# Finer-grained software pipelining of the combine phase: four-deep eT buffering, split high and low products, delayed tails, logits overlapped with the last expert products

A Trainium2 kernel in raw Bass, reviewed for correctness before it was run.

## The reference

~~~python
import numpy as np
import jax
import jax.numpy as jnp
def _softmax(x, axis=-1):
    return jax.nn.softmax(x, axis=axis)
def _gelu(x):
    return jax.nn.gelu(x, approximate=True)
def _silu(x):
    return jax.nn.silu(x)
def _sigmoid(x):
    return jax.nn.sigmoid(x)
def _layernorm(x, axis=-1, eps=1e-05):
    m = jnp.mean(x, axis=axis, keepdims=True)
    v = jnp.var(x, axis=axis, keepdims=True)
    return (x - m) / jnp.sqrt(v + eps)
def _scatter_add(tgt, idx, src, axis=0):
    return tgt.at[idx].add(src)
def _segment_sum(src, seg, n):
    return jax.ops.segment_sum(src, seg, n)
kernel_name = 'mk_sandwich_d1_jaxref_r4_2db92d'
def setup_inputs(seed: int=0):
    np.random.seed(seed)
    _w = jnp.asarray
    def _L0_attn_setup():
        import jax, jax.numpy as jnp
        import numpy as np
        DIM = 256
        EPS = 1e-05
        def _layernorm(x, w, b):
            mu = jnp.mean(x, axis=-1, keepdims=True)
            var = jnp.mean(jnp.square(x - mu), axis=-1, keepdims=True)
            return (x - mu) * jax.lax.rsqrt(var + EPS) * w + b
        key = jax.random.key(seed)
        ks = jax.random.split(key, 7)
        C = DIM
        x = jax.random.normal(ks[0], (4, 1024, C), dtype=jnp.float32)
        norm_w = jnp.ones((C,), dtype=jnp.float32)
        norm_b = jnp.zeros((C,), dtype=jnp.float32)
        s = 1.0 / np.sqrt(C)
        qkv_w = jax.random.uniform(ks[1], (3 * C, C), dtype=jnp.float32, minval=-s, maxval=s)
        qkv_b = jax.random.uniform(ks[2], (3 * C,), dtype=jnp.float32, minval=-s, maxval=s)
        proj_w = jax.random.uniform(ks[3], (C, C), dtype=jnp.float32, minval=-s, maxval=s)
        proj_b = jax.random.uniform(ks[4], (C,), dtype=jnp.float32, minval=-s, maxval=s)
        return {'x': x, 'norm_w': norm_w, 'norm_b': norm_b, 'qkv_w': qkv_w, 'qkv_b': qkv_b, 'proj_w': proj_w, 'proj_b': proj_b}
    _L0_attn_in = _L0_attn_setup()
    def _L0_ffn_setup():
        import jax, jax.numpy as jnp
        import numpy as np
        B, M, D = (4, 512, 256)
        N, P = (64, 32)
        key = jax.random.key(seed)
        k1, k2, k3, k4 = jax.random.split(key, 4)
        x = jax.random.normal(k1, (B, M, D), dtype=jnp.float32)
        phi = jax.random.normal(k2, (D, N, P), dtype=jnp.float32) * (1.0 / np.sqrt(D))
        W = jax.random.normal(k3, (N, D, D), dtype=jnp.float32) * (1.0 / np.sqrt(D))
        b = jax.random.normal(k4, (N, D), dtype=jnp.float32) * 0.01
        return {'x': x, 'phi': phi, 'W': W, 'b': b}
    _L0_ffn_in = _L0_ffn_setup()
    _d = {'L0_attn_x': _L0_attn_in['x'], 'L0_attn_norm_w': _L0_attn_in['norm_w'], 'L0_attn_norm_b': _L0_attn_in['norm_b'], 'L0_attn_qkv_w': _L0_attn_in['qkv_w'], 'L0_attn_qkv_b': _L0_attn_in['qkv_b'], 'L0_attn_proj_w': _L0_attn_in['proj_w'], 'L0_attn_proj_b': _L0_attn_in['proj_b'], 'L0_ffn_phi': _L0_ffn_in['phi'], 'L0_ffn_W': _L0_ffn_in['W'], 'L0_ffn_b': _L0_ffn_in['b']}
    _x0 = _d['L0_attn_x']
    _d['L0_attn_x'] = jax.random.normal(jax.random.fold_in(jax.random.key(seed), 1), (2, 2048, 256), dtype=_x0.dtype)
    del _x0
    return _d
def reference(L0_attn_x, L0_attn_norm_w, L0_attn_norm_b, L0_attn_qkv_w, L0_attn_qkv_b, L0_attn_proj_w, L0_attn_proj_b, L0_ffn_phi, L0_ffn_W, L0_ffn_b):
    def _L0_attn_ref(x, norm_w, norm_b, qkv_w, qkv_b, proj_w, proj_b):
        import jax, jax.numpy as jnp
        import numpy as np
        DIM = 256
        EPS = 1e-05
        def _layernorm(x, w, b):
            mu = jnp.mean(x, axis=-1, keepdims=True)
            var = jnp.mean(jnp.square(x - mu), axis=-1, keepdims=True)
            return (x - mu) * jax.lax.rsqrt(var + EPS) * w + b
        B, T, C = x.shape
        residual = x
        h = _layernorm(x, norm_w, norm_b)
        qkv = jnp.einsum('btc,oc->bto', h, qkv_w) + qkv_b
        q, k, v = (qkv[..., :C], qkv[..., C:2 * C], qkv[..., 2 * C:])
        attn = jnp.einsum('btc,bsc->bts', q, k) / jnp.sqrt(jnp.float32(C))
        o = jnp.einsum('bts,bsc->btc', attn, v)
        o = jnp.einsum('btc,oc->bto', o, proj_w) + proj_b
        return residual + o
    def _L0_ffn_ref(x, phi, W, b):
        import jax, jax.numpy as jnp
        import numpy as np
        B, M, D = (4, 512, 256)
        N, P = (64, 32)
        logits = jnp.einsum('bmd,dnp->bmnp', x, phi)
        dispatch = jax.nn.softmax(logits, axis=0)
        bsz, m, n, p = logits.shape
        combine = jax.nn.softmax(logits.reshape(bsz, m, n * p), axis=-1).reshape(bsz, m, n, p)
        slots = jnp.einsum('bmd,bmnp->bnpd', x, dispatch)
        y = jnp.einsum('bnpd,nde->bnpe', slots, W) + b[None, :, None, :]
        out = jnp.einsum('bnpd,bmnp->bmd', y, combine)
        return out
    x = L0_attn_x
    x = x + _layernorm(_L0_attn_ref(_layernorm(x, axis=-1), L0_attn_norm_w, L0_attn_norm_b, L0_attn_qkv_w, L0_attn_qkv_b, L0_attn_proj_w, L0_attn_proj_b), axis=-1)
    x = x + _layernorm(_L0_ffn_ref(_layernorm(x, axis=-1), L0_ffn_phi, L0_ffn_W, L0_ffn_b), axis=-1)
    return x
_drawn_inputs = setup_inputs
def setup_inputs(seed=0):
    import zlib
    import numpy as np
    out = dict(_drawn_inputs(seed))
    spreads = {'L0_attn_norm_w': (1.0, 0.2), 'L0_attn_norm_b': (0.0, 0.1)}
    factors = {'L0_attn_proj_b': 8.0, 'L0_ffn_b': 8.0}
    for name, (base, spread) in spreads.items():
        noise = np.random.default_rng([zlib.crc32(name.encode()), seed]).standard_normal(out[name].shape)
        drawn = base * np.exp(spread * noise) if base else spread * noise
        out[name] = jnp.asarray(drawn.astype(out[name].dtype))
    for name, factor in factors.items():
        out[name] = (out[name] * factor).astype(out[name].dtype)
    return out
~~~

## The kernel before

This version passed the check below.

Parts that the change does not touch are left out, as marked.

~~~python
import math
from contextlib import ExitStack
import concourse.bass as bass
from concourse import mybir
F32 = mybir.dt.float32
F16 = mybir.dt.float16
I32 = mybir.dt.int32
ALU = mybir.AluOpType
ACT = mybir.ActivationFunctionType
AX_X = mybir.AxisListType.X
P = 128
EPS = 1e-5
X_SCALE = 2.0 ** 10
S_SCALE = 2.0 ** 12
E_LOG = 14 * math.log(2.0)
TOP_EXP = 13
class Arena:
    def __init__(self, tensor, words):
        self.tensor, self.words, self.at = tensor, words, 0
    def take(self, words, dtype=F32, rows=P):
        assert self.at + words <= self.words, (self.at, words, self.words)
        view = self.tensor[0:rows, self.at:self.at + words]
        self.at += words
        return view if dtype == F32 else view.bitcast(dtype)
PASSED = []
# ... lines 26 to 28 left out
class Count:
# ... lines 30 to 37 left out
    def wait_apart(self):
        wait_apart(self.eng, self.sem, self.base + self.n)
    def enter(self, i, per):
        self.outer = (self.base, self.n, per)
        self.base, self.n = self.base + self.n + i * per, 0
# ... lines 43 to 46 left out
def build(nc, x, norm_w, norm_b, qkv_w, qkv_b, proj_wT, proj_b, phi, ffn_w, ffn_bT, out):
    B, T, C = x.shape
    N, D, _ = ffn_w.shape
    NP = phi.shape[1] * phi.shape[2]
    Q = phi.shape[2]
    NJ = T // P
    K = C // P
    KS = 3 * K
    NB = NP // 512
    NT = NP // P
    TB = 512 // P
    EP = P // Q
    GJ = 4
    NG = NJ // GJ
# ... lines 61 to 65 left out
    d_dram = nc.dram_tensor("logit_difference", [NJ, P, NP], F32, kind="Internal").ap()
    with ExitStack() as ctx:
        def sb(name, shape, dt=F32):
            return ctx.enter_context(nc.sbuf_tensor(name, shape, dt))
        def sem(name):
            return ctx.enter_context(nc.semaphore(name))
        xres = sb("xres", [P, B, NJ, C])
        phs = sb("phs", [P, 2, K, NP], F16)
        xT1 = sb("xT1", [P, 2, K, T], F16)
        ident = sb("ident", [P, P])
        ones = sb("ones", [1, P])
# ... lines 77 to 87 left out
        r_2 = sb("r_2", [P, 4096 + 2048 + 512])
        xdT = r_xdT[:, :].bitcast(F16).rearrange("p (h k t) -> p h k t", h=2, k=K)
        x3n = r_xn[:, :].bitcast(F16).rearrange("p (b j h c) -> p b j h c", b=B, j=NJ, h=2)
        yhl = r_xn[:, :].bitcast(F16).rearrange("p (b t h c) -> p b t h c", b=B, t=NT, h=2)
        yf = r_y[:, :].rearrange("p (b t c) -> p b t c", b=B, t=NT)
        a = Arena(r_xn, B * NJ * C)
# ... lines 94 to 99 left out
        G = a.take(K * (C + 1)).rearrange("p (k c) -> p k c", k=K)
# ... lines 101 to 108 left out
        U = a.take(K * C).rearrange("p (k c) -> p k c", k=K)
        S_sb = a.take(B * K * (C + 1)).rearrange("p (b k c) -> p b k c", b=B, k=K)
        R = a.take(B * K * C).rearrange("p (b k c) -> p b k c", b=B, k=K)
# ... lines 112 to 114 left out
        x3f = a.take(GJ * B * C).rearrange("p (j b c) -> p j b c", j=GJ, b=B)
        a = Arena(r_2, 6656)
        Wt = a.take(4096).rearrange("p (w n k e) -> p w n k e", w=2, n=EP, k=K)
        xT = a.take(1024).rearrange("p (w c) -> p w c", w=2)
        xd = a.take(GJ * C).rearrange("p (j c) -> p j c", j=GJ)
        xbuf = sb("xbuf", [P, 4, C + 1])
        a = Arena(r_1, 6144)
        sF = a.take(2048).rearrange("p (w s n) -> p w s n", w=2, s=B)
        shl = a.take(2048, F16).rearrange("p (w h s n) -> p w h s n", w=2, h=2, s=B)
        dS = a.take(1024).rearrange("p (w n) -> p w n", w=2)
        a = Arena(r_2, 6656)
        a.take(4096)
        slT = a.take(2048).rearrange("p (k n b q) -> p k n b q", k=K, n=TB * EP, b=B)
        yT = a.take(512).rearrange("p (e b n) -> p e b n", e=K, b=B)
        a = Arena(r_1, 6144)
        E1, E0, l0 = a.take(2048), a.take(2048), a.take(2048)
        dB = r_xdT[:, 0:2048]
        a = Arena(r_2, 6656)
        eT = a.take(1024, F16).rearrange("p (w h m) -> p w h m", w=2, h=2)
        a = Arena(r_y, B * NT * C)
        c1 = a.take(512).rearrange("p (w c) -> p w c", w=2)
        u = a.take(512).rearrange("p (w c) -> p w c", w=2)
        fo = a.take(512).rearrange("p (w c) -> p w c", w=2)
        fz = a.take(512).rearrange("p (w c) -> p w c", w=2)
        sm = Arena(small, 384)
        bcol, qbc = sm.take(KS), sm.take(KS)
        mv = sm.take(16).rearrange("p (i s) -> p i s", s=2)
        mvx = sm.take(64).rearrange("p (b j s) -> p b j s", b=B, j=NJ)
        rx = sm.take(64).rearrange("p (s b j) -> p s b j", s=2, b=B)
        ve = sm.take(16)
        rr = sm.take(8)
        nm = sm.take(8)
        pm = sm.take(2)
        gm = sm.take(2)
        sg = sm.take(2)
        isg = sm.take(2)
        kap = sm.take(2)
# ... lines 152 to 158 left out
        psL = ctx.enter_context(nc.psum_tensor("psL", [P, 2048], F32))
        bk = [ctx.enter_context(nc.psum_tensor(f"bk{i}", [P, 512], F32)) for i in range(4)]
# ... lines 161 to 188 left out
        yTp_done, yT_ready, yN_done, yN_evac = sem("yTp_done"), sem("yT_ready"), sem("yN_done"), sem("yN_evac")
        yh_ready, yl_ready = sem("yh_ready"), sem("yl_ready")
        l_done, m1_ready, m0_ready, E1_ready, E0_ready = (
            sem("l_done"), sem("m1_ready"), sem("m0_ready"), sem("E1_ready"), sem("E0_ready"))
        eT_done, eTh_ready, eTl_ready, comb_done = (
            sem("eT_done"), sem("eTh_ready"), sem("eTl_ready"), sem("comb_done"))
        c1_ready, u_ready, fin_ready = sem("c1_ready"), sem("u_ready"), sem("fin_ready")
        dB_loaded = sem("dB_loaded")
        out_stored = [sem(f"out_stored{i}") for i in range(2)]
        N_PAR = 8
        block = ctx.enter_context(nc.Block())
        @block.sync
        def _(sp):
# ... lines 202 to 230 left out
            def store(b, j, fin):
                wait_apart(sp, fin_ready, fin + 2)
                w = 1 - b
                sp.dma_start(out_v[:, b, bass.ds(j, 1), :].rearrange("p j c -> p (j c)"),
# ... lines 235 to 245 left out
        def _(pool):
# ... lines 247 to 275 left out
            with pool.Fori(0, NG) as g:
# ... lines 277 to 308 left out
                pool.wait_ge(x3_ready, g + 1)
                nc.gpsimd.tensor_tensor(xd, x3f[:, :, 0, :], x3f[:, :, 1, :], ALU.subtract).then_inc(xd_ready, 1)
                own.leave(NG)
            pool.wait_ge(gmax_in, 2)
            nc.gpsimd.partition_all_reduce(gm[:, 1:2], pm[:, 1:2], P, bass.bass_isa.ReduceOp.max).then_inc(gmax_out, 1)
            pool.wait_ge(gmax_in, 3)
            def finish(b, j, seq, n):
                w = 1 - b
                t = tl[:, w, :]
                pool.wait_ge(u_ready, seq + 3)
                own.add(nc.gpsimd.tensor_tensor(t[:, 0:1], zz[:, w, bass.ds(j, 1), 0], zz[:, w, bass.ds(j, 1), 1], ALU.add))
                own.wait()
# ... lines 321 to 338 left out
                nc.gpsimd.tensor_tensor(fo[:, w, :], fz[:, w, :],
                                        xres[:, b, bass.ds(j, 1), :].rearrange("p j c -> p (j c)"),
                                        ALU.add).then_inc(fin_ready, 1)
            finish(1, 0, 0, 0)
            with pool.Fori(1, NJ) as j:
# ... lines 344 to 349 left out
        def _(act):
# ... lines 351 to 354 left out
            act.dma_start(bT[:, :, :], ffn_bT.rearrange("(k p) n -> p k n", p=P)).then_inc(par_loaded, 16)
            act.sem_inc(hT_evac, 2)
            act.sem_inc(d_copied, 2)
            def copy(o, i, scale=1.0):
                return nc.scalar.activation(o, i, ACT.Copy, scale=scale)
            act.wait_ge(wprod_done, 1)
            copy(G[:, 0, :], bk[0][:, 0:C + 1]).then_inc(wprod_evac, 1)
            copy(G[:, 1, :], bk[1][:, 0:C + 1]).then_inc(wprod_evac, 1)
            copy(U, bk[2][:, :].rearrange("p (k c) -> p k c", k=K)).then_inc(wprod_evac, 1)
            copy(g_row, bk[3][0:1, 0:C + 1]).then_inc(wprod_evac, 1)
            copy(u_row, psL[0:1, 1536:1536 + C]).then_inc(wprod_evac, 1)
            for b in range(B):
                act.wait_ge(xh_used, NJ * (b + 1))
                for k in range(K):
                    copy(S_sb[:, b, k, :], psL[:, (b * K + k) * 512:(b * K + k) * 512 + C + 1]).then_inc(S_evac, 1)
            act.wait_ge(crow_done, 1)
            copy(c_row, bk[3][0:1, :]).then_inc(crow_evac, 1)
            act.wait_ge(R_done, 1)
            for b in range(B):
                copy(R[:, b], bk[b][:, :].rearrange("p (k c) -> p k c", k=K)).then_inc(R_evac, 1)
            copy(r_row, bk[2][0:1, :]).then_inc(R_evac, 1)
            act.wait_ge(A_done, 1)
            for b in range(B):
                copy(A_sb[:, b], psL[:, b * 512:(b + 1) * 512].rearrange("p (k c) -> p k c", k=K),
                     scale=1.0 / math.sqrt(C)).then_inc(A_evac, 1)
            act.wait_ge(abc_done, 1)
            copy(abc[:, :, :], psL[:, 1024:1536].rearrange("p (b c) -> p b c", b=B)).then_inc(abc_ready, 1)
            with act.Fori(0, NG) as g:
                for jj in range(GJ):
                    act.wait_ge(hT_done, g * GJ + jj + 3)
                    act.wait_ge(y_done, g * GJ + jj + 1)
                    copy(xT[:, jj % 2, :], bk[jj % 2][:, :]).then_inc(hT_evac, 1)
                act.wait_ge(r2_ready, g + 1)
                for jj in range(GJ):
# ... lines 389 to 394 left out
                for b in range(B):
                    copy(x3n[:, b, bass.ds(g * GJ, GJ), 0, :], x3f[:, :, b, :]).then_inc(x3h_ready, 1)
                for jj in range(GJ):
                    act.wait_ge(x3T_done, g * GJ + jj + 1)
                    pv = psL[:, (jj % 2) * 512:(jj % 2 + 1) * 512].rearrange("p (w k t) -> p w k t", w=2, k=K)
                    cols = bass.ds((g * GJ + jj) * P, P)
                    copy(xT1[:, 0, :, cols], pv[:, 0])
                    copy(xdT[:, 0, :, cols], pv[:, 1]).then_inc(x3Th_ready, 1)
            def block_act(nb, with_y):
                for j in range(NJ):
# ... lines 405 to 410 left out
                    act.wait_ge(d_stored[j % 2], nb * (8 * NJ) + (16 * (j // 2) + 16))
                    copy(dS[:, j % 2, :], bk[j % 2][:, :]).then_inc(d_copied, 1)
                    if with_y and (j % 4 == 1 and j > 1):
                        y_evac(nb - 1, (j - 5) // 4)
                if with_y:
                    y_evac(nb - 1, 3)
            def y_evac(yb_, q):
                act.wait_ge(yN_done, yb_ * TB + (q + 2))
                copy(yf[:, :, bass.ds(yb_ * TB + q, 1), :].rearrange("p b t c -> p b (t c)"),
                     bk[3][:, :].rearrange("p (b c) -> p b c", b=B)).then_inc(yN_evac, 1)
            act.wait_ge(phi_split, 1)
            block_act(0, False)
            with act.Fori(1, NB) as nb:
                block_act(nb, True)
            for q in range(TB):
                y_evac(NB - 1, q)
            act.wait_ge(gmax_in, 3)
            act.wait_ge(slots_used, NB * NJ + 2)
            act.wait_ge(yN_evac, NB * TB + 1)
            for b in (1, 0):
                for h in range(2):
                    t8 = slice(8 * h, 8 * h + 8)
                    nc.scalar.activation(yhl[:, b, t8, 0, :], yf[:, b, t8, :], ACT.Identity,
                                         scale=sg[:, 1:2]).then_inc(yh_ready, 1)
            def hi(m, par):
                act.wait_ge(eT_done, m + 1)
                act.wait_ge(comb_done, m + 1)
                copy(eT[:, par, 0, :], bk[par][:, :]).then_inc(eTh_ready, 1)
            def expo(b, j, half):
                src, dst = (psL, E1) if b else (l0, E0)
                w = 1 - b
                nc.scalar.activation(dst[:, 1024 * half:1024 * half + 1024], src[:, 1024 * half:1024 * half + 1024],
                                     ACT.Exp, bias=ebias[:, w:w + 1], scale=kap[:, 0:1],
                                     accum_out=zz[:, w, bass.ds(j, 1), half]).then_inc(
                                         E1_ready if b else E0_ready, 1)
            def c1_copy(b, seq, m_end):
                act.wait_ge(comb_done, m_end + 2)
                act.wait_ge(u_ready, seq + 1)
                copy(c1[:, 1 - b, :], bk[3 - b][:, 256:512]).then_inc(c1_ready, 1)
            def comb_act(j, first):
                if not first:
                    hi(8 * j - 4, 0)
                    hi(8 * j - 3, 1)
                act.wait_ge(m1_ready, j + 1)
                expo(1, j, 0)
                if not first:
                    hi(8 * j - 2, 0)
                expo(1, j, 1)
                if not first:
                    hi(8 * j - 1, 1)
                    c1_copy(0, 2 * j - 1, 8 * j)
                hi(8 * j, 0)
                hi(8 * j + 1, 1)
                act.wait_ge(m0_ready, j + 1)
                expo(0, j, 0)
                hi(8 * j + 2, 0)
                expo(0, j, 1)
                hi(8 * j + 3, 1)
                c1_copy(1, 2 * j, 8 * j + 4)
            comb_act(0, True)
            with act.Fori(1, NJ) as j:
                comb_act(j, False)
            for gq in range(4):
                hi(8 * NJ - 4 + gq, gq % 2)
            c1_copy(0, 2 * NJ - 1, 8 * NJ)
        @block.vector
        def _(dve):
            own = Count(dve, dve_own)
            V = nc.vector
            dve.sem_inc(y_read, 2)
            dve.sem_inc(s_split, 2)
            dve.sem_inc(slots_evac, 4)
            dve.sem_inc(eTl_ready, 2)
            dve.sem_inc(u_ready, 2)
            for i in range(2):
                dve.sem_inc(d_stored[i], 16)
                dve.sem_inc(out_stored[i], 16)
            own.add(V.memset(xbuf[:, :, C:C + 1], 1.0))
            dve.wait_ge(par_loaded, 16 * N_PAR)
            for s in range(KS):
                own.add(V.tensor_tensor_reduce(junk, w_raw[:, s, :], bbc, 1.0, 0.0, ALU.mult, ALU.add, bcol[:, s:s + 1]))
                own.wait()
            own.add(V.tensor_tensor(w_aug[:, :, 0:C], w_raw, wbc.unsqueeze(1).broadcast_to([P, KS, C]), ALU.mult))
            V.tensor_tensor(w_aug[:, :, C], bcol, qbc, ALU.add).then_inc(waug_ready, 1)
            for g in range(4):
# ... lines 496 to 507 left out
                for i in range(8):
# ... lines 509 to 512 left out
                    V.tensor_scalar(xbuf[:, t % 4, 0:C], xres[:, b, j, :], mvx[:, b, j, 0:1], rx[:, 1, b, j:j + 1],
                                    ALU.subtract, ALU.mult).then_inc(xh_ready, 1)
            def pow2_scale(i):
                c = slice(i, i + 1)
# ... lines 517 to 525 left out
            V.tensor_reduce(pm[:, 0:1], phf.rearrange("p k n -> p (k n)"), AX_X, ALU.max,
                            apply_absolute_value=True).then_inc(gmax_in, 1)
            dve.wait_ge(gmax_out, 1)
            pow2_scale(0)
# ... lines 530 to 533 left out
            V.scalar_tensor_tensor(phs[:, 1].rearrange("p k n -> p (k n)"), phf.rearrange("p k n -> p (k n)"),
                                   sg[:, 0:1], phs[:, 0].rearrange("p k n -> p (k n)"), ALU.mult,
                                   ALU.subtract).then_inc(phi_split, 1)
            dve.wait_ge(A_done, 1)
            V.scalar_tensor_tensor(a_row, bk[3][0:1, :], 1.0 / math.sqrt(C), pb2, ALU.mult, ALU.add).then_inc(arow_ready, 1)
            dve.wait_ge(xh_used, B * NJ)
            with dve.Fori(0, NG) as g:
                own.enter(g, 27)
                t0 = g * GJ
                def xhat(jj):
                    dve.wait_ge(hT_done, t0 + jj + 1)
                    for b in range(B):
                        ins = V.tensor_scalar(xbuf[:, 2 * (jj % 2) + b, 0:C],
                                              xres[:, b, bass.ds(t0 + jj, 1), :].rearrange("p j c -> p (j c)"),
                                              mvx[:, b, bass.ds(t0 + jj, 1), 0], rx[:, 1, b, bass.ds(t0 + jj, 1)],
                                              ALU.subtract, ALU.mult)
                    ins.then_inc(xh_ready, 1)
                def attn(jj):
# ... lines 552 to 579 left out
                for i in range(8):
                    ins = V.tensor_scalar(x3f[:, i // 2, i % 2, :],
                                          xres[:, i % 2, bass.ds(t0 + i // 2, 1), :].rearrange("p j c -> p (j c)"),
                                          mv[:, i, 0:1], rr[:, i:i + 1], ALU.subtract, ALU.mult)
                    if i < 7:
                        own.add(ins)
# ... lines 586 to 588 left out
                for b in range(B):
                    dve.wait_ge(x3h_ready, 2 * g + b + 1)
                    V.tensor_tensor(x3n[:, b, bass.ds(t0, GJ), 1, :], x3f[:, :, b, :],
                                    x3n[:, b, bass.ds(t0, GJ), 0, :], ALU.subtract).then_inc(x3l_ready, 1)
                for jj in range(GJ):
                    dve.wait_ge(x3Th_ready, t0 + jj + 1)
                    pv = psL[:, (jj % 2) * 512:(jj % 2 + 1) * 512].rearrange("p (w k t) -> p w k t", w=2, k=K)
                    cols = bass.ds((t0 + jj) * P, P)
                    own.add(V.tensor_tensor(xT1[:, 1, :, cols], pv[:, 0], xT1[:, 0, :, cols], ALU.subtract))
                    V.tensor_tensor(xdT[:, 1, :, cols], pv[:, 1], xdT[:, 0, :, cols], ALU.subtract).then_inc(x3Tl_ready, 1)
                own.leave(NG)
            def block_dve(nb, with_y):
                for j in range(NJ):
# ... lines 602 to 605 left out
                    V.scalar_tensor_tensor(shl[:, j % 2, 1], sF[:, j % 2], S_SCALE, shl[:, j % 2, 0],
                                           ALU.mult, ALU.subtract).then_inc(s_split, 1)
                    if with_y and j % 4 == 2:
                        y_bias(nb - 1, j // 4)
                dve.wait_ge(slots_used, nb * NJ + (NJ + 2))
# ... lines 611 to 618 left out
            def y_bias(yb_, q):
# ... lines 620 to 627 left out
                        ALU.add).then_inc(yT_ready, 1)
                dve.wait_ge(yT_ready, (yb_ * TB + q) * 2 + 4)
                own.add(V.tensor_reduce(ymx[:, bass.ds(yb_ * TB + q, 1)], yT.rearrange("p e b n -> p (e b n)"),
                                        AX_X, ALU.max, apply_absolute_value=True))
            own.enter(0, NJ)
            block_dve(0, False)
            own.leave(1)
            with dve.Fori(1, NB) as nb:
                own.enter(nb - 1, NJ + TB)
                block_dve(nb, True)
                own.leave(NB - 1)
            for q in range(TB):
                y_bias(NB - 1, q)
            own.wait()
            V.tensor_reduce(pm[:, 1:2], ymx, AX_X, ALU.max).then_inc(gmax_in, 1)
            dve.wait_ge(gmax_out, 2)
            pow2_scale(1)
            dve.sem_inc(gmax_in, 1)
            def lo(m, par):
                dve.wait_ge(eTh_ready, m + 1)
                V.tensor_tensor(eT[:, par, 1, :], bk[par][:, :], eT[:, par, 0, :], ALU.subtract).then_inc(eTl_ready, 1)
            def maxima(j, w, last):
                own.wait()
                own.add(V.tensor_reduce(m1[:, w:w + 1], m4[:, 4 * w:4 * w + 4], AX_X, ALU.max))
                own.wait()
                V.tensor_scalar(ebias[:, w:w + 1], m1[:, w:w + 1], kap[:, 1:2], E_LOG, ALU.mult, ALU.add).then_inc(last, 1)
            def add_max(j, kb):
                c = slice(512 * kb, 512 * kb + 512)
                own.add(V.tensor_tensor_reduce(l0[:, c], psL[:, c], dB[:, c], 1.0, -3.0e38, ALU.add, ALU.max,
                                               m4[:, 4 + kb:5 + kb]))
            def tail(b, seq):
                w = 1 - b
                dve.wait_ge(c1_ready, seq + 1)
                own.add(V.tensor_tensor(u[:, w, :], bk[3 - b][:, 0:256], c1[:, w, :], ALU.add))
                own.wait()
                own.add(V.bn_stats(stat[:, w, :], u[:, w, :]))
                own.wait_apart()
                V.bn_aggr(mvC[:, w, :], stat[:, w, :]).then_inc(u_ready, 1)
            def comb_dve(j, first):
                if not first:
                    lo(8 * j - 4, 0)
                    lo(8 * j - 3, 1)
                for kb in range(4):
                    dve.wait_ge(l_done, 4 * j + kb + 1)
                    own.add(V.tensor_reduce(m4[:, kb:kb + 1], psL[:, 512 * kb:512 * kb + 512], AX_X, ALU.max))
                maxima(j, 0, m1_ready)
                if not first:
                    lo(8 * j - 2, 0)
                if not first:
                    dve.wait_ge(E0_ready, 2 * j)
                dve.wait_ge(dB_loaded, 16 * j + 16)
                wait_apart(dve, E1_ready, 2 * j + 2)
                add_max(j, 0)
                add_max(j, 1)
                if not first:
                    lo(8 * j - 1, 1)
                add_max(j, 2)
                add_max(j, 3)
                maxima(j, 1, m0_ready)
                if not first:
                    dve.wait_ge(fin_ready, 2 * j)
                    tail(0, 2 * j - 1)
                for gq in range(4):
                    lo(8 * j + gq, gq % 2)
                if not first:
                    dve.wait_ge(fin_ready, 2 * j + 1)
                tail(1, 2 * j)
            def y_lo():
                for i, (b, h) in enumerate(((1, 0), (1, 1), (0, 0), (0, 1))):
                    t8 = slice(8 * h, 8 * h + 8)
                    dve.wait_ge(yh_ready, i + 1)
                    V.scalar_tensor_tensor(yhl[:, b, t8, 1, :], yf[:, b, t8, :], sg[:, 1:2], yhl[:, b, t8, 0, :],
                                           ALU.mult, ALU.subtract).then_inc(yl_ready, 1)
            y_lo()
            own.enter(0, 10 + 2)
            comb_dve(0, True)
            own.leave(1)
            with dve.Fori(1, NJ) as j:
                own.enter(j - 1, 10 + 4)
                comb_dve(j, False)
                own.leave(NJ - 1)
            for gq in range(4):
                lo(8 * NJ - 4 + gq, gq % 2)
            dve.wait_ge(fin_ready, 2 * NJ)
            tail(0, 2 * NJ - 1)
        @block.tensor
        def _(pe):
            mm = nc.tensor.matmul
            pe.sem_inc(hT_done, 2)
            pe.sem_inc(y_done, 2)
            pe.sem_inc(slots_used, 2)
            pe.sem_inc(comb_done, 2)
            pe.wait_ge(waug_ready, 1)
            wq, wk, wv = w_aug[:, 0:K], w_aug[:, K:2 * K], w_aug[:, 2 * K:3 * K]
            for i in range(K):
                for k in range(K):
                    mm(bk[i][:, 0:C + 1], wk[:, k, i * P:(i + 1) * P], wq[:, k, :], start=(k == 0), stop=(k == K - 1))
            for i in range(K):
                for k in range(K):
                    mm(bk[2][:, i * C:(i + 1) * C], wv[:, k, i * P:(i + 1) * P], wpT[:, k, :], start=(k == 0), stop=(k == K - 1))
            for k in range(K):
                mm(bk[3][0:1, 0:C + 1], wk[:, k, C:C + 1], wq[:, k, :], start=(k == 0), stop=(k == K - 1))
            for k in range(K):
                ins = mm(psL[0:1, 1536:1536 + C], wv[:, k, C:C + 1], wpT[:, k, :], start=(k == 0), stop=(k == K - 1))
            ins.then_inc(wprod_done, 1)
            for b in range(B):
                if b == 1:
                    pe.wait_ge(wprod_evac, 5)
                for j in range(NJ):
                    t = b * NJ + j
                    pe.wait_ge(xh_ready, t + 1)
                    for k in range(K):
                        o = (b * K + k) * 512
                        ins = mm(psL[:, o:o + C + 1], xbuf[:, t % 4, k * P:(k + 1) * P], xbuf[:, t % 4, :],
                                 start=(j == 0), stop=(j == NJ - 1))
                    ins.then_inc(xh_used, 1)
            pe.wait_ge(pool_const, 1)
            pe.wait_ge(S_evac, 4)
            for b in range(B):
                for k in range(K):
                    ins = mm(bk[3][0:1, b * C + k * P:b * C + (k + 1) * P], S_sb[:, b, k, C:C + 1], ident[:, :],
                             start=True, stop=True)
            ins.then_inc(crow_done, 1)
            for b in range(B):
                for i in range(K):
                    for k in range(K):
                        mm(bk[b][:, i * C:(i + 1) * C], S_sb[:, b, k, i * P:(i + 1) * P], U[:, k, :], start=(k == 0), stop=False)
                    if b == 0 and i == 0:
                        pe.wait_ge(crow_evac, 1)
                    mm(bk[b][:, i * C:(i + 1) * C], c_row[:, b * C + i * P:b * C + (i + 1) * P], u_row, start=False, stop=True)
            for b in range(B):
                for k in range(K):
                    mm(bk[2][0:1, b * C:(b + 1) * C], S_sb[:, b, k, C:C + 1], U[:, k, :], start=(k == 0), stop=False)
                ins = mm(bk[2][0:1, b * C:(b + 1) * C], tcount[:, :], u_row, start=False, stop=True)
            ins.then_inc(R_done, 1)
            pe.wait_ge(R_evac, 3)
            for b in range(B):
                for i in range(K):
                    for k in range(K):
                        mm(psL[:, b * 512 + i * C:b * 512 + (i + 1) * C], G[:, k, i * P:(i + 1) * P], R[:, b, k, :], start=(k == 0), stop=False)
                    mm(psL[:, b * 512 + i * C:b * 512 + (i + 1) * C], g_row[:, i * P:(i + 1) * P], r_row[:, b * C:(b + 1) * C], start=False, stop=True)
            for b in range(B):
                for k in range(K):
                    mm(bk[3][0:1, b * C:(b + 1) * C], G[:, k, C:C + 1], R[:, b, k, :], start=(k == 0), stop=False)
                ins = mm(bk[3][0:1, b * C:(b + 1) * C], g_row[:, C:C + 1], r_row[:, b * C:(b + 1) * C], start=False, stop=True)
            ins.then_inc(A_done, 1)
            pe.wait_ge(arow_ready, 1)
            mm(psL[:, 1024:1536], ones[:, :], a_row, start=True, stop=True).then_inc(abc_done, 1)
            pe.wait_ge(A_evac, 2)
            pe.wait_ge(abc_ready, 1)
            with pe.Fori(0, NG) as g:
# ... lines 779 to 788 left out
                def h_product(jj):
                    pe.wait_ge(hT_evac, t0 + jj + 3)
                    pe.wait_ge(y_read, t0 + jj + 1)
                    for b in range(B):
                        for k in range(K):
                            i = b * K + k
                            ins = mm(bk[2 + jj % 2][:, b * C:(b + 1) * C], xT[:, jj % 2, i * P:(i + 1) * P],
                                     A_sb[:, b, k, :], start=(k == 0), stop=(k == K - 1))
                    ins.then_inc(y_done, 1)
# ... lines 798 to 805 left out
                for jj in range(GJ):
                    if jj >= 2:
                        pe.wait_ge(x3Tl_ready, t0 + jj - 1)
                    for w in range(2):
                        for k in range(K):
                            src = xd[:, jj, k * P:(k + 1) * P] if w else x3f[:, jj, 1, k * P:(k + 1) * P]
                            o = (jj % 2) * 512 + (w * K + k) * P
                            ins = nc.tensor.transpose(psL[:, o:o + P], src, ident[:, :])
# ... lines 814 to 817 left out
            def d_tile(nb, j):
                pe.wait_ge(d_copied, nb * NJ + (j + 1))
                for k in range(K):
                    for hx, hp in ((0, 0), (0, 1), (1, 0)):
                        ins = mm(bk[j % 2][:, :], xdT[:, hx, k, j * P:(j + 1) * P], phs[:, hp, k, bass.ds(nb * 512, 512)],
                                 start=(k == 0 and hx + hp == 0), stop=(k == K - 1 and hx == 1))
                ins.then_inc(d_done, 1)
            def slots(nb, j):
# ... lines 826 to 828 left out
                for k in range(K):
                    for b in range(B):
                        i = k * B + b
                        for hx, hs in ((0, 0), (0, 1), (1, 0)):
                            ins = mm(psL[:, i * 512:(i + 1) * 512], x3n[:, b, j, hx, k * P:(k + 1) * P],
                                     shl[:, j % 2, hs, b, :], start=(j == 0 and hx + hs == 0), stop=(j == NJ - 1 and hx == 1))
                ins.then_inc(slots_used, 1)
            def y_product(yb_, q):
# ... lines 837 to 840 left out
                for n in range(EP):
                    for e in range(K):
                        for k in range(K):
                            o = e * 256 + n * 64
                            ins = mm(bk[2][:, o:o + 64], Wt[:, q % 2, n, k, e * P:(e + 1) * P],
                                     slT[:, k, q * EP + n].rearrange("p b q -> p (b q)"), start=(k == 0), stop=(k == K - 1))
                ins.then_inc(yTp_done, 1)
# ... lines 848 to 855 left out
            YT0 = 2
            pe.sem_inc(yT_ready, 2)
            pe.sem_inc(yN_evac, 1)
            pe.sem_inc(yN_done, 1)
            def block_pe(nb, with_y):
                d_tile(nb, 0)
                d_tile(nb, 1)
                for j in range(NJ):
                    slots(nb, j)
                    if with_y and j % 4 == 1:
                        y_product(nb - 1, j // 4)
                    if j + 2 < NJ:
                        d_tile(nb, j + 2)
                    if with_y and j % 4 == 3:
                        y_turn(nb - 1, j // 4)
            block_pe(0, False)
            with pe.Fori(1, NB) as nb:
                block_pe(nb, True)
            def logits(j):
                for kb in range(4):
                    for k in range(K):
                        for hx, hp in ((0, 0), (0, 1), (1, 0)):
                            ins = mm(psL[:, kb * 512:(kb + 1) * 512], xT1[:, hx, k, bass.ds(j * P, P)],
                                     phs[:, hp, k, kb * 512:(kb + 1) * 512],
                                     start=(k == 0 and hx + hp == 0), stop=(k == K - 1 and hx == 1))
                    ins.then_inc(l_done, 1)
            def e_turn(b, m, gq):
                pe.wait_ge(eTl_ready, m + 1)
                E = E1 if b else E0
                for i in range(4):
                    o = gq * 512 + i * P
                    ins = nc.tensor.transpose(bk[gq % 2][:, i * P:(i + 1) * P], E[:, o:o + P], ident[:, :])
                ins.then_inc(eT_done, 1)
            def comb(b, seq, m, gq):
                pe.wait_ge(eTl_ready, m + 3)
                if gq == 0:
                    pe.wait_ge(u_ready, seq + 1)
                o = bk[3 - b]
                for i in range(4):
                    t = gq * 4 + i
                    mm(o[:, :], eT[:, gq % 2, 0, i * P:(i + 1) * P], yhl[:, b, t].rearrange("p h c -> p (h c)"),
                       start=(t == 0), stop=False)
                    ins = mm(o[:, 256:512], eT[:, gq % 2, 1, i * P:(i + 1) * P], yhl[:, b, t, 0, :],
                             start=False, stop=(t == NT - 1))
                ins.then_inc(comb_done, 1)
            def combine(b, seq, ahead):
                for gq in range(4):
                    if gq == 0 and not ahead:
                        e_turn(b, 4 * seq, 0)
                        e_turn(b, 4 * seq + 1, 1)
                    comb(b, seq, 4 * seq + gq, gq)
                    if gq < 2:
                        e_turn(b, 4 * seq + gq + 2, gq + 2)
            def comb_pe(j, first):
                if not first:
                    pe.wait_ge(E0_ready, 2 * j)
                    e_turn(0, 8 * j - 4, 0)
                    e_turn(0, 8 * j - 3, 1)
                logits(j)
                if not first:
                    combine(0, 2 * j - 1, True)
                pe.wait_ge(E1_ready, 2 * j + 2)
                if first:
                    pe.wait_ge(yl_ready, 4)
                combine(1, 2 * j, False)
            for q in range(TB):
                y_product(NB - 1, q)
                y_turn(NB - 1, q)
            comb_pe(0, True)
            with pe.Fori(1, NJ) as j:
                comb_pe(j, False)
            pe.wait_ge(E0_ready, 2 * NJ)
            combine(0, 2 * NJ - 1, False)
def kernel(**inputs):
    import numpy as np
    import concourse.bacc as bacc
    from concourse.bass_utils import run_bass_kernel_spmd
    nc = bacc.Bacc("TRN2", target_bir_lowering=False, num_devices=1)
    laid = {
        "x": inputs["L0_attn_x"],
        "norm_w": inputs["L0_attn_norm_w"],
        "norm_b": inputs["L0_attn_norm_b"],
        "qkv_w": inputs["L0_attn_qkv_w"],
        "qkv_b": np.reshape(inputs["L0_attn_qkv_b"], (-1, 128)).T,
        "proj_wT": np.transpose(inputs["L0_attn_proj_w"]),
        "proj_b": inputs["L0_attn_proj_b"],
        "phi": inputs["L0_ffn_phi"],
        "ffn_w": inputs["L0_ffn_W"],
        "ffn_bT": np.transpose(inputs["L0_ffn_b"]),
    }
    arrays, args = {}, []
    for name, a in laid.items():
        a = np.ascontiguousarray(a)
        arrays[f"in_{name}"] = a
        args.append(nc.dram_tensor(f"in_{name}", a.shape, mybir.dt.from_np(a.dtype), kind="ExternalInput").ap())
    out = nc.dram_tensor("out", laid["x"].shape, F32, kind="ExternalOutput").ap()
# ... lines 952 to 955 left out
~~~

## The change

The change keeps TensorE fed during the combine phase. It doubles `eT` to four slots and splits each combine step into a `high` product, which needs only the fp16 high part, and a `low` product, which follows when VectorE has the residual. Transposes start on half a row of exponentials. The b=1 tail moves into the next trip, and the first logits are interleaved with the last expert products.

~~~diff
--- before.py
+++ after.py
@@ -129,9 +129,9 @@
         a = Arena(r_1, 6144)
         E1, E0, l0 = a.take(2048), a.take(2048), a.take(2048)
         dB = r_xdT[:, 0:2048]
         a = Arena(r_2, 6656)
-        eT = a.take(1024, F16).rearrange("p (w h m) -> p w h m", w=2, h=2)
+        eT = a.take(2048, F16).rearrange("p (w h m) -> p w h m", w=4, h=2)
         a = Arena(r_y, B * NT * C)
         c1 = a.take(512).rearrange("p (w c) -> p w c", w=2)
         u = a.take(512).rearrange("p (w c) -> p w c", w=2)
         fo = a.take(512).rearrange("p (w c) -> p w c", w=2)
@@ -431,48 +431,51 @@
                 for h in range(2):
                     t8 = slice(8 * h, 8 * h + 8)
                     nc.scalar.activation(yhl[:, b, t8, 0, :], yf[:, b, t8, :], ACT.Identity,
                                          scale=sg[:, 1:2]).then_inc(yh_ready, 1)
-            def hi(m, par):
+            def hi(m, gq):
                 act.wait_ge(eT_done, m + 1)
                 act.wait_ge(comb_done, m + 1)
-                copy(eT[:, par, 0, :], bk[par][:, :]).then_inc(eTh_ready, 1)
+                copy(eT[:, gq, 0, :], bk[gq % 2][:, :]).then_inc(eTh_ready, 1)
             def expo(b, j, half):
                 src, dst = (psL, E1) if b else (l0, E0)
                 w = 1 - b
                 nc.scalar.activation(dst[:, 1024 * half:1024 * half + 1024], src[:, 1024 * half:1024 * half + 1024],
                                      ACT.Exp, bias=ebias[:, w:w + 1], scale=kap[:, 0:1],
                                      accum_out=zz[:, w, bass.ds(j, 1), half]).then_inc(
                                          E1_ready if b else E0_ready, 1)
             def c1_copy(b, seq, m_end):
-                act.wait_ge(comb_done, m_end + 2)
+                act.wait_ge(comb_done, m_end + 4)
                 act.wait_ge(u_ready, seq + 1)
                 copy(c1[:, 1 - b, :], bk[3 - b][:, 256:512]).then_inc(c1_ready, 1)
             def comb_act(j, first):
                 if not first:
                     hi(8 * j - 4, 0)
                     hi(8 * j - 3, 1)
+                    c1_copy(1, 2 * j - 2, 8 * j - 4)
+                    hi(8 * j - 2, 2)
                 act.wait_ge(m1_ready, j + 1)
                 expo(1, j, 0)
                 if not first:
-                    hi(8 * j - 2, 0)
+                    hi(8 * j - 1, 3)
                 expo(1, j, 1)
-                if not first:
-                    hi(8 * j - 1, 1)
-                    c1_copy(0, 2 * j - 1, 8 * j)
                 hi(8 * j, 0)
                 hi(8 * j + 1, 1)
                 act.wait_ge(m0_ready, j + 1)
                 expo(0, j, 0)
-                hi(8 * j + 2, 0)
+                hi(8 * j + 2, 2)
                 expo(0, j, 1)
-                hi(8 * j + 3, 1)
-                c1_copy(1, 2 * j, 8 * j + 4)
+                if not first:
+                    c1_copy(0, 2 * j - 1, 8 * j)
+                hi(8 * j + 3, 3)
             comb_act(0, True)
             with act.Fori(1, NJ) as j:
                 comb_act(j, False)
-            for gq in range(4):
-                hi(8 * NJ - 4 + gq, gq % 2)
+            hi(8 * NJ - 4, 0)
+            hi(8 * NJ - 3, 1)
+            c1_copy(1, 2 * NJ - 2, 8 * NJ - 4)
+            hi(8 * NJ - 2, 2)
+            hi(8 * NJ - 1, 3)
             c1_copy(0, 2 * NJ - 1, 8 * NJ)
         @block.vector
         def _(dve):
             own = Count(dve, dve_own)
@@ -642,11 +645,11 @@
             V.tensor_reduce(pm[:, 1:2], ymx, AX_X, ALU.max).then_inc(gmax_in, 1)
             dve.wait_ge(gmax_out, 2)
             pow2_scale(1)
             dve.sem_inc(gmax_in, 1)
-            def lo(m, par):
+            def lo(m, gq):
                 dve.wait_ge(eTh_ready, m + 1)
-                V.tensor_tensor(eT[:, par, 1, :], bk[par][:, :], eT[:, par, 0, :], ALU.subtract).then_inc(eTl_ready, 1)
+                V.tensor_tensor(eT[:, gq, 1, :], bk[gq % 2][:, :], eT[:, gq, 0, :], ALU.subtract).then_inc(eTl_ready, 1)
             def maxima(j, w, last):
                 own.wait()
                 own.add(V.tensor_reduce(m1[:, w:w + 1], m4[:, 4 * w:4 * w + 4], AX_X, ALU.max))
                 own.wait()
@@ -666,58 +669,62 @@
             def comb_dve(j, first):
                 if not first:
                     lo(8 * j - 4, 0)
                     lo(8 * j - 3, 1)
+                    dve.wait_ge(fin_ready, 2 * j - 1)
+                    tail(1, 2 * j - 2)
                 for kb in range(4):
                     dve.wait_ge(l_done, 4 * j + kb + 1)
                     own.add(V.tensor_reduce(m4[:, kb:kb + 1], psL[:, 512 * kb:512 * kb + 512], AX_X, ALU.max))
                 maxima(j, 0, m1_ready)
                 if not first:
-                    lo(8 * j - 2, 0)
-                if not first:
+                    lo(8 * j - 2, 2)
                     dve.wait_ge(E0_ready, 2 * j)
                 dve.wait_ge(dB_loaded, 16 * j + 16)
-                wait_apart(dve, E1_ready, 2 * j + 2)
+                wait_apart(dve, E1_ready, 2 * j + 1)
                 add_max(j, 0)
                 add_max(j, 1)
                 if not first:
-                    lo(8 * j - 1, 1)
+                    lo(8 * j - 1, 3)
+                wait_apart(dve, E1_ready, 2 * j + 2)
                 add_max(j, 2)
                 add_max(j, 3)
                 maxima(j, 1, m0_ready)
+                for gq in range(3):
+                    lo(8 * j + gq, gq)
                 if not first:
                     dve.wait_ge(fin_ready, 2 * j)
                     tail(0, 2 * j - 1)
-                for gq in range(4):
-                    lo(8 * j + gq, gq % 2)
-                if not first:
-                    dve.wait_ge(fin_ready, 2 * j + 1)
-                tail(1, 2 * j)
+                lo(8 * j + 3, 3)
             def y_lo():
                 for i, (b, h) in enumerate(((1, 0), (1, 1), (0, 0), (0, 1))):
                     t8 = slice(8 * h, 8 * h + 8)
                     dve.wait_ge(yh_ready, i + 1)
                     V.scalar_tensor_tensor(yhl[:, b, t8, 1, :], yf[:, b, t8, :], sg[:, 1:2], yhl[:, b, t8, 0, :],
                                            ALU.mult, ALU.subtract).then_inc(yl_ready, 1)
             y_lo()
-            own.enter(0, 10 + 2)
+            own.enter(0, 10)
             comb_dve(0, True)
             own.leave(1)
             with dve.Fori(1, NJ) as j:
                 own.enter(j - 1, 10 + 4)
                 comb_dve(j, False)
                 own.leave(NJ - 1)
-            for gq in range(4):
-                lo(8 * NJ - 4 + gq, gq % 2)
+            lo(8 * NJ - 4, 0)
+            lo(8 * NJ - 3, 1)
+            dve.wait_ge(fin_ready, 2 * NJ - 1)
+            tail(1, 2 * NJ - 2)
+            lo(8 * NJ - 2, 2)
+            lo(8 * NJ - 1, 3)
             dve.wait_ge(fin_ready, 2 * NJ)
             tail(0, 2 * NJ - 1)
         @block.tensor
         def _(pe):
             mm = nc.tensor.matmul
             pe.sem_inc(hT_done, 2)
             pe.sem_inc(y_done, 2)
             pe.sem_inc(slots_used, 2)
-            pe.sem_inc(comb_done, 2)
+            pe.sem_inc(comb_done, 4)
             pe.wait_ge(waug_ready, 1)
             wq, wk, wv = w_aug[:, 0:K], w_aug[:, K:2 * K], w_aug[:, 2 * K:3 * K]
             for i in range(K):
                 for k in range(K):
@@ -870,63 +877,96 @@
                         y_turn(nb - 1, j // 4)
             block_pe(0, False)
             with pe.Fori(1, NB) as nb:
                 block_pe(nb, True)
-            def logits(j):
-                for kb in range(4):
+            def logits(j, kbs):
+                for kb in kbs:
                     for k in range(K):
                         for hx, hp in ((0, 0), (0, 1), (1, 0)):
                             ins = mm(psL[:, kb * 512:(kb + 1) * 512], xT1[:, hx, k, bass.ds(j * P, P)],
                                      phs[:, hp, k, kb * 512:(kb + 1) * 512],
                                      start=(k == 0 and hx + hp == 0), stop=(k == K - 1 and hx == 1))
                     ins.then_inc(l_done, 1)
-            def e_turn(b, m, gq):
+            def turn(b, j, m, gq):
+                pe.wait_ge(E1_ready if b else E0_ready, 2 * j + 1 + gq // 2)
                 pe.wait_ge(eTl_ready, m + 1)
                 E = E1 if b else E0
                 for i in range(4):
                     o = gq * 512 + i * P
                     ins = nc.tensor.transpose(bk[gq % 2][:, i * P:(i + 1) * P], E[:, o:o + P], ident[:, :])
                 ins.then_inc(eT_done, 1)
-            def comb(b, seq, m, gq):
-                pe.wait_ge(eTl_ready, m + 3)
+            def high(b, seq, m, gq):
+                pe.wait_ge(eTh_ready, m + 1)
                 if gq == 0:
                     pe.wait_ge(u_ready, seq + 1)
-                o = bk[3 - b]
                 for i in range(4):
                     t = gq * 4 + i
-                    mm(o[:, :], eT[:, gq % 2, 0, i * P:(i + 1) * P], yhl[:, b, t].rearrange("p h c -> p (h c)"),
+                    mm(bk[3 - b][:, :], eT[:, gq, 0, i * P:(i + 1) * P], yhl[:, b, t].rearrange("p h c -> p (h c)"),
                        start=(t == 0), stop=False)
-                    ins = mm(o[:, 256:512], eT[:, gq % 2, 1, i * P:(i + 1) * P], yhl[:, b, t, 0, :],
+            def low(b, m, gq):
+                pe.wait_ge(eTl_ready, m + 3)
+                for i in range(4):
+                    t = gq * 4 + i
+                    ins = mm(bk[3 - b][:, 256:512], eT[:, gq, 1, i * P:(i + 1) * P], yhl[:, b, t, 0, :],
                              start=False, stop=(t == NT - 1))
                 ins.then_inc(comb_done, 1)
-            def combine(b, seq, ahead):
-                for gq in range(4):
-                    if gq == 0 and not ahead:
-                        e_turn(b, 4 * seq, 0)
-                        e_turn(b, 4 * seq + 1, 1)
-                    comb(b, seq, 4 * seq + gq, gq)
-                    if gq < 2:
-                        e_turn(b, 4 * seq + gq + 2, gq + 2)
             def comb_pe(j, first):
+                m = 8 * j
+                if first:
+                    turn(1, j, m, 0)
+                    turn(1, j, m + 1, 1)
+                else:
+                    turn(0, j - 1, m - 3, 1)
+                    low(1, m - 5, 3)
+                    logits(j, range(4))
+                    pe.wait_ge(yl_ready, 4)
+                    high(0, 2 * j - 1, m - 4, 0)
+                    turn(0, j - 1, m - 2, 2)
+                    high(0, 2 * j - 1, m - 3, 1)
+                    turn(0, j - 1, m - 1, 3)
+                    low(0, m - 4, 0)
+                    high(0, 2 * j - 1, m - 2, 2)
+                    turn(1, j, m, 0)
+                    low(0, m - 3, 1)
+                    high(0, 2 * j - 1, m - 1, 3)
+                    turn(1, j, m + 1, 1)
+                    low(0, m - 2, 2)
+                if first:
+                    pe.wait_ge(yl_ready, 1)
+                high(1, 2 * j, m, 0)
+                turn(1, j, m + 2, 2)
                 if not first:
-                    pe.wait_ge(E0_ready, 2 * j)
-                    e_turn(0, 8 * j - 4, 0)
-                    e_turn(0, 8 * j - 3, 1)
-                logits(j)
-                if not first:
-                    combine(0, 2 * j - 1, True)
-                pe.wait_ge(E1_ready, 2 * j + 2)
+                    low(0, m - 1, 3)
+                high(1, 2 * j, m + 1, 1)
+                turn(1, j, m + 3, 3)
+                low(1, m, 0)
                 if first:
-                    pe.wait_ge(yl_ready, 4)
-                combine(1, 2 * j, False)
+                    pe.wait_ge(yl_ready, 2)
+                high(1, 2 * j, m + 2, 2)
+                turn(0, j, m + 4, 0)
+                low(1, m + 1, 1)
+                high(1, 2 * j, m + 3, 3)
+                low(1, m + 2, 2)
             for q in range(TB):
                 y_product(NB - 1, q)
+                logits(0, (q,))
                 y_turn(NB - 1, q)
             comb_pe(0, True)
             with pe.Fori(1, NJ) as j:
                 comb_pe(j, False)
-            pe.wait_ge(E0_ready, 2 * NJ)
-            combine(0, 2 * NJ - 1, False)
+            m = 8 * NJ
+            turn(0, NJ - 1, m - 3, 1)
+            low(1, m - 5, 3)
+            high(0, 2 * NJ - 1, m - 4, 0)
+            turn(0, NJ - 1, m - 2, 2)
+            high(0, 2 * NJ - 1, m - 3, 1)
+            turn(0, NJ - 1, m - 1, 3)
+            low(0, m - 4, 0)
+            high(0, 2 * NJ - 1, m - 2, 2)
+            low(0, m - 3, 1)
+            high(0, 2 * NJ - 1, m - 1, 3)
+            low(0, m - 2, 2)
+            low(0, m - 1, 3)
 def kernel(**inputs):
     import numpy as np
     import concourse.bacc as bacc
     from concourse.bass_utils import run_bass_kernel_spmd
~~~

## The check

The check is the build for the chip, then a run in the instruction-level simulator with its race detector on. The run must end, and the outputs must be finite and agree with the reference within bounds. The ways it can end:

A. it passes
B. a data race: two accesses to the same memory (SBUF, PSUM or DRAM) that nothing orders, a PSUM bank conflict among them
C. a semaphore race: a wait that different increments can meet, or an increment or clear that is not ordered with a wait and can change what the wait sees
D. deadlock or hang: instructions wait on each other for ever, whether the build finds the cycle, the simulator stops, or the run times out
E. NaN or inf turns up in an output or on the way
F. wrong values: finite, but they differ from the reference by more than the check allows
G. a read of memory that was never written or still holds another tile's data, or an access out of bounds
H. the build refuses the kernel: no space, an operand or instruction that the hardware rules do not allow, or a check of the builder such as low-precision accumulation
I. the chip stops the program with an error

## The review, before the run

Sizes: NJ=16, NB=4, NT=16, TB=4. Write m=8j.

**eT slots.** `a.take(2048, F16)` gives 4096 halves, which is 4×2×512. It now covers r_2 words 0–2047, exactly `Wt[:, 0]`. `hi` writes only after `eT_done`, and PE raises that after every `y_product`, so Wt is dead. Slot reuse: `comb_done` starts at 4, so `hi(m)` waiting for m+1 means `low(m-4)` is finished. `high(m-4)` precedes it in PE order.

**PE order.** Turns per trip run m-3…m+4, highs m-4…m+3, lows m-5…m+2. The prologue covers turns 0–4, highs 0–3 and lows 0–2. The epilogue covers turns 125–127, highs 124–127 and lows 123–127. Each index occurs once, in order.

**bk[0], bk[1].** `turn(m)` waits for `eTl_ready` ≥ m+1. With the initial 2, that means `lo(m-2)` is done, and `lo` follows `hi`. Safe.

**bk[2], bk[3].** `high` at gq 0 waits for `u_ready` ≥ seq+1, so tail seq-2 is done. That tail waited for `c1_ready`, so both readers are finished. `c1_copy` waits for m_end+4, which is the last low of its group. The start flag is on t=0 over the whole bank, and the two open groups lie in different banks.

**psL.** `add_max` 0 and 1 follow `E1_ready` 2j+1 while ACT reads banks 2 and 3. Banks 2 and 3 follow 2j+2. `logits(j)` follows `E0_ready` ≥ 2j-1. That implies `m0_ready` j, hence every `add_max(j-1)` and both E1 reads.

**E1, E0, l0, ebias.** Turns gq 0 and 1 read columns 0–1023 after one increment; 2 and 3 read the rest after two. ACT overwrites E0 half 0 after `hi(m-3)` and half 1 after `hi(m-1)`. The E1 halves are covered by `hi(m-7)` and `hi(m-5)`. l0 and ebias keep the E0 wait and the second E1 wait.

**yhl and the r_y overlay.** `yl_ready` ≥ 1 covers t 0–7 of b=1, ≥ 2 covers t 8–15, and ≥ 4 precedes every b=0 product. The first `c1` write lands on yf of b=0 and no longer has the direct wait of 4 before it. It waits for `comb_done` 8, i.e. `low(3)`, which waits for `eTl_ready` 6, i.e. `lo(3)`. DVE issues that after `y_lo()`. Ordered.

**Tails and own counts.** The first trip adds 4+1+4+1 = 10; later trips add 14. Both match `enter`. Tails run in seq order 0…31. Shown code implies an initial `fin_ready` of 2 (`store` waits for `fin + 2`). Then 2j-1 means finishes through seq 2j-4, the previous user of `u[:, 0]`.

**Deadlock, trip j=1 (m=8).** `turn(5)` needs `lo(3)`. `low(3)` takes `comb_done` to 8. `hi(4)` and `hi(5)` release `lo(4)` and `lo(5)`, and `c1_copy(1, 0, 4)` passes at 8. `tail(1, 0)` runs, the reduces see `l_done` 8, and `m1_ready` 2 releases `expo(1,1,0)`. `hi(7)` precedes `expo(1,1,1)`, while DVE's `lo(7)` needs only the first half. `low(7)` comes before `high(9)`, so `c1_copy(0,1,8)` passes before `hi(11)`. `turn(12)` needs `lo(10)`, which DVE issues before `tail(0,1)`. Later trips repeat this shifted. The moved b=1 tail stands before the dB wait of its trip, so a store that SP issues before the next dB load cannot block it.

**Early logits, least trusted.** `logits(0, (q,))` writes psL bank q after `y_product(NB-1, q)`. It is safe only if the hidden waits of `y_product` cover all four slot evacuations. The product at q=0 reads `slT` for both k and both b, and each (k, b) pair sits in its own psL bank. The four initial `slots_evac` credits suggest one copy per bank, so that wait must cover all four. Evacuation split by q instead would race.

**Numerics.** The same terms are summed in a slightly different order. `low` reads the residual only after `eTl_ready` m+3, so nothing unwritten is read.

Chances: A 83%, B 6%, C 2%, D 4%, E 0.5%, F 1.5%, G 1%, H 1.5%, I 0.5%.

Forecast: A.

## The result

The version passed the check.

## Which parts matter

Each of these was run through the same check:

- the change without its part at lines 133 to 447 (from `eT = a.take(1024, F16).rearrange("p (w h m) -> p w h m", w=2, h=2)`) of the kernel before: was refused by the build ("IndexError: index 2 for dimension 1 is out of range [0, 2) for [128, 2, 2, 512]. Note bass does not support negative indexing. /   line 349, in build: @block.scalar /   line 470, in _: comb_act(0, True)")
- the change without its part at lines 473 to 679 (from `for gq in range(4):`) of the kernel before: was refused by the build ("AssertionError: (12, 14) /   line 988, in kernel: build(nc, *args, out) /   line 476, in build: @block.vector")
- the change without its part at lines 874 to 928 (from `def logits(j):`) of the kernel before: gave wrong values ("output 0 (2, 2048, 256): relative error 1.268e-01 (under 2e-2 is asked for); farthest at (1, 1808, 176): 2.334467887878418 for 0.8231725096702576")

## Why

The version passed. The places below were the riskiest. The orderings are read from the printed code, and three runs with a part left out bear on some of them.

**eT slots.** ACT writes `eT[:, gq, 0, :]`, DVE writes `eT[:, gq, 1, :]`, and `high` and `low` read the same index. `hi(m)` waits for `comb_done` ≥ m+1. With four initial credits this means `low(m-4)`, the last reader of that slot, is done. With the PE part left out, the old `comb` read `eT[:, gq % 2, ...]` from data the new ACT and DVE code stored in four slots. Blocks 2 and 3 then reused blocks 0 and 1. The output was finite and wrong (1.268e-01), which fits this reading. With the part at lines 133 to 447 left out, `eT` kept two slots and the build refused `hi(8 * j + 2, 2)` as out of range.

**comb_done totals.** There are 128 `low` calls and 4 credits, so the count ends at 132. The last `c1_copy(0, 2 * NJ - 1, 8 * NJ)` waits for exactly 8·16+4 = 132. With the initial 2 left in place the count could reach 130 at most, so ACT would hang at that wait or at an earlier one (not run).

**DVE own counts.** The first trip adds 4+1+4+1 = 10, and later trips add two tails of 2, giving 14. With the part at lines 473 to 679 left out, the moved `tail(1, 2 * j - 2)` vanished and the build stopped with (12, 14).

**Order of the low residuals and the b=0 tail.** This is a tight place for a deadlock.
- In PE order, `turn(1, j, m + 2, 2)` stands before `low(0, m - 1, 3)`. That turn waits for `eTl_ready` ≥ m+3, which is `lo(m)`.
- `c1_copy(0, 2 * j - 1, 8 * j)` waits for that `low`, and `tail(0, 2 * j - 1)` waits for the copy.
- DVE now runs `for gq in range(3): lo(8 * j + gq, gq)` before the tail, so the chain ends.
- In the old DVE order the tail stood first. The tail would then wait, through ACT, for a `low` held behind a turn that waits for a `lo` behind the tail: a cycle (not run).

**Exponentials by halves.** `turn` waits for `2 * j + 1 + gq // 2`, so blocks 0 and 1 need one half and blocks 2 and 3 need both. ACT rewrites E0 half 0 after `hi(8 * j - 3, 1)` and half 1 after `hi(8 * j - 1, 3)`. Both of these wait for the turns that read those columns.

**psL.** `add_max` 0 and 1 follow `E1_ready` 2j+1, while ACT reads only banks 2 and 3 of psL. `add_max` 2 and 3 follow 2j+2. A single early wait would let DVE and ACT read banks 2 and 3 together (not run). `logits(j)` follows `E0_ready` ≥ 2j-1, which implies every read of the previous trip.

**bk[2] and bk[3].** `high` at gq 0 waits for `u_ready` ≥ seq+1, so the tail of seq-2 is finished. The two sums open at once lie in different banks, so one start flag cannot clear the other's bits.

**What stays open.** The waits in `y_product` that let `logits(0, (q,))` write psL early are left out above. The pass shows that no race was reported there, but not which line orders it. The order of output stores and dB loads on the sync engine is also unseen. No run left out the new order inside `comb_act`, the later lines of `comb_dve`, or the four credits on their own.

## On a chip

No run on a chip is shown, and neither version has a timing above, so the gain from the overlap is open. Bank separation between engines rests on the kernel's semaphores and each engine's program order: the Trainium skill's "PSUM — Partial Sum Buffer" page says the hardware neither arbitrates nor stalls on a collision, but raises an error and can return wrong data. How close the output comes to the bound with the chip's own `Exp` tables is not shown either.

## The review in hindsight

The forecast was right. What decided it was the count of turns, highs and lows over prologue, loop and epilogue, together with the walk through trip j=1. The slot reasoning ("`hi(m)` waiting for m+1 means `low(m-4)` is finished") and the count of 10 and 14 are the two contracts the runs with parts left out touched.

There is one gap, in the deadlock paragraph. It says "`turn(12)` needs `lo(10)`, which DVE issues before `tail(0,1)`". That is true, but this order is not what prevents a hang. `tail(0,1)` waits for a copy that waits for `low(7)`, and `low(7)` stands before `turn(12)` on PE. So `lo(10)` could even follow the tail without closing a cycle. The need that matters is `turn(10)`: it stands before `low(7)` and waits for `lo(8)`. The review passed over that pair, though the code does satisfy it.

The early logits were rightly named as least trusted, with the unseen wait stated as a condition. The pass is consistent with that condition.

## What to carry to other kernels

When a buffer gets more slots, check writer index, reader index, initial credits and every wait offset together; here the run with the old PE part, whose reader keeps the old slot rule, gave finite wrong values, while two other mismatches stopped the build. When work moves across a loop boundary, recount the declared instructions per trip, the first trip separately. A mismatch that stays inside the index range can pass the build and, as here, show up in the comparison with the reference, so trace that one by hand.
